# A change to a kernel

A Trainium2 kernel in raw Bass. Each change is traced through the code before it is run; then its result is given, and at the end why.

## The inputs

The reference program's inputs, by name, type and shape:

~~~text
L0_attn_x: float32 [4, 1024, 256]
L0_attn_W0: float32 [256, 256]
L0_attn_A_init: float32 [256, 8]
L0_attn_B_init: float32 [8, 256]
L0_attn_log_lr: float32 [256]
L0_attn_Wq: float32 [256, 256]
L0_attn_Wk: float32 [256, 256]
L0_attn_Wv: float32 [256, 256]
L0_attn_Wo: float32 [256, 256]
L0_attn_Wg: float32 [256, 256]
L0_attn_ln_g: float32 [256]
L0_attn_ln_b: float32 [256]
L0_attn_ls_g: float32 [256]
L0_ffn_gate_w: float32 [16, 256]
L0_ffn_Wg: float32 [16, 512, 256]
L0_ffn_Wu: float32 [16, 512, 256]
L0_ffn_Wd: float32 [16, 256, 512]
L0_ffn_Ws_g: float32 [512, 256]
L0_ffn_Ws_u: float32 [512, 256]
L0_ffn_Ws_d: float32 [256, 512]
L1_attn_gamma: float32 [256]
L1_attn_beta: float32 [256]
L1_attn_Wq: float32 [256, 1024]
L1_attn_Wkv: float32 [256, 2048]
L1_attn_Wo: float32 [1024, 256]
L1_ffn_Wr: float32 [8, 256]
L1_ffn_br: float32 [8]
L1_ffn_Wl1: float32 [8, 256, 1024]
L1_ffn_bl1: float32 [8, 1024]
L1_ffn_Wl2: float32 [8, 512, 256]
L1_ffn_bl2: float32 [8, 256]
L1_ffn_biases_N: float32 [8]
~~~

## The kernel

This version passes the check below. Parts that the changes do not touch are left out, as marked.

~~~python
from contextlib import ExitStack
import numpy as np
import concourse.bass as bass
from concourse import mybir
F32 = mybir.dt.float32
F32R = mybir.dt.float32r
I32 = mybir.dt.int32
U32 = mybir.dt.uint32
ALU = mybir.AluOpType
ACT = mybir.ActivationFunctionType
AX = mybir.AxisListType.X
ds = bass.ds
P = 128
B, T, C = 4, 1024, 256
N = B * T
NT = N // P
KC = C // P
CH = 512
# ... lines 19 to 23 left out
CAP = 2 * T // E0
KF = F0 // P
HEADS, DH = 16, 64
INNER = HEADS * DH
PAIRS = HEADS // 2
TB = T // P
QKV = 3 * 2 * DH
SCALE = DH ** -0.5
# ... lines 32 to 35 left out
class Steps:
    def __init__(self, eng, sem, per_turn=None):
        self.eng, self.sem, self.per_turn = eng, sem, per_turn
# ... lines 39 to 41 left out
    def end(self, turns):
        assert self.k == self.per_turn, (self.k, self.per_turn)
        self.base, self.turn, self.k = self.base + turns * self.per_turn, None, 0
    def done(self, ins):
        ins.then_inc(self.sem, 1)
        self.k += 1
    def wait(self):
        at = self.base + self.k
        self.eng.wait_ge(self.sem, at if self.turn is None else self.turn * self.per_turn + at)
class Scope:
# ... lines 52 to 57 left out
        ps = self.ctx.enter_context(self.nc.psum_tensor(f"{self.name}_ps", [P, 8 * CH], F32))
        self.all_banks = ps[:, :]
        return [ps[:, i * CH:(i + 1) * CH] for i in range(8)]
    def sem(self, name):
        self.held.append(self.nc.alloc_semaphore(f"{self.name}_{name}"))
        return self.held[-1]
# ... lines 64 to 67 left out
    def sems(self, name, n=2):
        return [self.sem(f"{name}{i}") for i in range(n)]
# ... lines 70 to 73 left out
class Norm:
    def __init__(self, s, name):
        self.stats = s.sb(name + "_stats", NT * 6)
        self.mean, self.var, self.rstd, self.t, self.u, self.std = (s.sb(f"{name}_{x}", NT) for x in ("mean", "var", "rstd", "t", "u", "std"))
        self.var_ready, self.std_ready = s.sem(name + "_var_ready"), s.sem(name + "_std_ready")
# ... lines 79 to 106 left out
def normalize(nc, name, d, first):
    with ExitStack() as ctx:
# ... lines 109 to 115 left out
        nx, nh = Norm(s, "nx"), Norm(s, "nh")
# ... lines 117 to 123 left out
        ps = s.banks()
        consts = s.sem("consts")
        x_in = s.sems("x_in", 8)
        dve_steps = s.sem("dve_steps")
        x_added = s.sem("x_added")
        loaded, squashed, gated = s.sems("loaded"), s.sems("squashed"), s.sems("gated")
        stage_ready = s.sems("stage_ready")
        turned_ps = s.sems("turned_ps")
        turned_sb = s.sems("turned_sb")
        stored = s.sems("stored")
        log_ps, log_sb = s.sems("log_ps"), s.sems("log_sb")
        x_stored = s.sem("x_stored")
        logs_stored = s.sem("logs_stored")
        H = NCH // 2
        with nc.Block() as block:
            @block.sync
            def _(sp):
# ... lines 141 to 158 left out
                if not first:
                    with sp.Fori(0, H) as i:
                        for u in range(2):
                            sp.wait_ge(turned_sb[u], KC * H + KC * (i + 1))
                            for c in range(KC):
                                sp.dma_start(d.hT1[c * P:(c + 1) * P, ds(i * T + u * CH, CH)],
# ... lines 165 to 174 left out
            def _(dve):
                st = Steps(dve, dve_steps)
                if first:
                    for g in range(NCH):
                        dve.wait_ge(x_in[g], 16)
                        for t in range(g * TC, (g + 1) * TC):
                            st.done(dve.bn_stats(nx.stats[:, t * 6:t * 6 + 6], x[:, t * C:(t + 1) * C]))
                else:
                    for g in range(NCH):
                        dve.wait_ge(x_in[g], 16)
                    with dve.Fori(0, H) as i:
                        st.loop(i, 2 * (2 + TC))
                        for u in range(2):
# ... lines 188 to 195 left out
                            for t in range(TC):
                                ins = dve.bn_stats(nx.stats[:, ds(i * (2 * TC * 6) + (u * TC + t) * 6, 6)],
                                                   x[:, ds(i * (2 * TC * C) + (u * TC + t) * C, C)])
                                st.done(ins)
                            dve.nop().then_inc(gated[u], 1)
                    st.end(H)
                nx.spread(dve, st)
                nx.invert(dve, st)
                with dve.Fori(0, H) as i:
                    st.loop(i, 2 * 2 * TC)
                    for u in range(2):
                        dve.wait_ge(turned_ps[u], KC * i)
                        dve.wait_ge(stored[u], 16 * i)
                        for t in range(TC):
                            at = i * (2 * TC) + (u * TC + t)
                            ins = dve.tensor_scalar(stage[u][:, t * C:(t + 1) * C], x[:, ds(at * C, C)],
                                                    nx.mean[:, ds(at, 1)], nx.rstd[:, ds(at, 1)], ALU.subtract, ALU.mult)
                            st.done(ins)
                        st.wait()
                        dve.nop().then_inc(stage_ready[u], 1)
# ... lines 216 to 221 left out
                st.done(dve.reciprocal(nx.t[:, :], nx.rstd[:, :]))
                st.wait()
                st.done(dve.tensor_tensor(out=nx.t[:, :], in0=nx.t[:, :], in1=nh.mean[:, :], op=ALU.mult))
                st.done(dve.tensor_tensor(out=nh.rstd[:, :], in0=nx.rstd[:, :], in1=nh.rstd[:, :], op=ALU.mult))
                st.wait()
                st.done(dve.tensor_tensor(out=nh.mean[:, :], in0=nx.t[:, :], in1=nx.mean[:, :], op=ALU.add))
                st.wait()
                with dve.Fori(0, H) as i:
                    st.loop(i, 2 * TC)
                    for u in range(2):
# ... lines 232 to 238 left out
                        dve.nop().then_inc(stage_ready[u], 1)
# ... lines 240 to 265 left out
            def _(act):
# ... lines 267 to 272 left out
                nx.root(act)
# ... lines 274 to 295 left out
def first_layer(nc, d):
    with ExitStack() as ctx:
# ... lines 298 to 303 left out
        pos = s.sb("pos", T)
# ... lines 305 to 310 left out
        work = s.sb("work", T, rows=B * E0)
# ... lines 312 to 320 left out
        ps = s.banks()
        consts, router_in = s.sem("consts"), s.sem("router_in")
        prep, prep_ps = s.sem("prep"), s.sem("prep_ps")
        lr_exp = s.sem("lr_exp")
        rt_ps, rt_dve, rt_act, rows_ps, rows_sb = (s.sem(x) for x in ("rt_ps", "rt_dve", "rt_act", "rows_ps", "rows_sb"))
        picked, picks_ps = s.sem("picked"), s.sem("picks_ps")
        k_ps, v_ps, y_ps, q_ps, g_ps, o_ps, ffn_ps, dn_ps = (s.sem(x) for x in ("k_ps", "v_ps", "y_ps", "q_ps", "g_ps", "o_ps", "ffn_ps", "dn_ps"))
        k_done, y_done, th_done, gel_done, dn_done = (s.sem(x) for x in ("k_done", "y_done", "th_done", "gel_done", "dn_done"))
        v_read, q_read, o_done, hid_done, s_done = (s.sem(x) for x in ("v_read", "q_read", "o_done", "hid_done", "s_done"))
        dve_steps = s.sem("dve_steps")
        xr_in, s_made, s_out, z_out = s.sems("xr_in"), s.sems("s_made"), s.sems("s_out"), s.sems("z_out")
        z_made = s.sems("z_made")
        HB = NCH // 2
        N_CONST = 15
        with nc.Block() as block:
# ... lines 336 to 356 left out
            def _(pe):
                pe.wait_ge(router_in, 32)
                for t in range(NT):
                    b, j = t // TB, t % TB
# ... lines 361 to 368 left out
                for j in range(TB):
                    bank = 6 + j // 4
                    last = pe.transpose(ps[bank][0:B * E0, (j % 4) * P:(j % 4 + 1) * P], probs[:, j * B * E0:(j + 1) * B * E0], ident[:, :])
# ... lines 372 to 374 left out
                def project(bank, w, c, rhs, signal):
                    for k in range(KC):
                        last = pe.matmul(bank, w[:, k * C + c * P:k * C + (c + 1) * P], rhs(k), start=k == 0, stop=k == KC - 1)
                    last.then_inc(signal, 1)
                with pe.Fori(0, HB) as i:
                    for u in range(2):
                        g = i * 2 + u
                        def h(k):
                            return d.hT[:, ds(i * T + k * N + u * CH, CH)]
                        def xn(k):
                            return d.xnT[:, ds(i * T + k * N + u * CH, CH)]
                        def up(f):
                            pair = ps[4 + 2 * (f % 2):6 + 2 * (f % 2)]
                            for w, bank in zip((sg, su), pair):
                                for k in range(KC):
                                    last = pe.matmul(bank, w[:, k * F0 + f * P:k * F0 + (f + 1) * P], xn(k), start=k == 0, stop=k == KC - 1)
# ... lines 391 to 434 left out
            def _(act):
# ... lines 436 to 442 left out
                with act.Fori(0, HB) as i:
                    for u in range(2):
# ... lines 445 to 466 left out
                        act.nop().then_inc(z_made[u], 1)
            @block.vector
            def _(dve):
# ... lines 470 to 494 left out
                with dve.Fori(0, HB) as i:
                    st.loop(i, 2 * (2 * 3 + 4 * KC) + KC)
                    for u in range(2):
# ... lines 498 to 554 left out
                        dve.nop().then_inc(s_made[u], 1)
# ... lines 556 to 558 left out
                dve.nop().then_inc(picked, 1)
# ... lines 560 to 563 left out
def experts(nc, d):
    with ExitStack() as ctx:
# ... lines 566 to 574 left out
        ps = s.banks()
        consts, picked, go = s.sem("consts"), s.sem("picked"), s.sem("go")
        w_in, gathered, scattered = s.sems("w_in"), s.sems("gathered"), s.sems("scattered")
        t_ps, xt_done, ffn_ps, gel_done, hid_done, dn_ps, eo_done = (s.sem(x) for x in ("t_ps", "xt_done", "ffn_ps", "gel_done", "hid_done", "dn_ps", "eo_done"))
        HE = E0 // 2
        with nc.Block() as block:
# ... lines 581 to 595 left out
            def _(pool):
                by_expert = d.slot_row[:, :].rearrange("p (b e) -> p b e", b=B)
                def gather(i, u):
# ... lines 599 to 602 left out
                    pool.sem_inc(go, 1)
# ... lines 604 to 606 left out
                def scatter(i, u):
                    pool.wait_ge(eo_done, B * (i * 2 + u + 1))
                    pool.wait_ge(scattered[1 - u], 16 * B * (i + u))
                    pool.sem_inc(go, 1)
                    for b in range(B):
                        pool.indirect_dma_start(out=d.z, out_offset=bass.IndirectOffsetOnAxis(ap=rows[u][:, b:b + 1], axis=0),
                                                in_=eo[u][:, b * C:(b + 1) * C], in_offset=None,
                                                compute_op=ALU.add).then_inc(scattered[u], 16)
                gather(0, 0)
                with pool.Fori(0, HE - 1) as i:
                    gather(i, 1)
                    scatter(i, 0)
                    gather(i + 1, 0)
                    scatter(i, 1)
                gather(HE - 1, 1)
                scatter(HE - 1, 0)
                scatter(HE - 1, 1)
                for u in range(2):
                    pool.wait_ge(scattered[u], 16 * B * HE)
            @block.tensor
            def _(pe):
                def turn(i, u):
                    e = i * 2 + u
                    pe.wait_ge(gathered[u], 16 * B * (i + 1))
                    pe.wait_ge(xt_done, KC * e)
                    for c in range(KC):
                        for b in range(B):
                            last = pe.transpose(ps[c][:, b * P:(b + 1) * P], xg[u][:, b * C + c * P:b * C + (c + 1) * P], ident[:, :])
                        last.then_inc(t_ps, 1)
                def expert(i, u, follow):
                    e = i * 2 + u
                    pe.wait_ge(xt_done, KC * (e + 1))
                    pe.wait_ge(w_in[u], 48 * (i + 1))
                    for f in range(KF):
                        pe.wait_ge(hid_done, KF * e + max(f - 1, 0))
                        for w, bank in ((wg[u], ps[2 + 2 * (f % 2)]), (wu[u], ps[3 + 2 * (f % 2)])):
                            for k in range(KC):
                                last = pe.matmul(bank, w[:, k * F0 + f * P:k * F0 + (f + 1) * P], xT[u][k][:, :], start=k == 0, stop=k == KC - 1)
                        last.then_inc(ffn_ps, 1)
                    follow()
                    pe.wait_ge(eo_done, B * e)
                    pe.wait_ge(hid_done, KF * (e + 1))
                    for b in range(B):
                        for f in range(KF):
                            last = pe.matmul(ps[6 + b // 2][:, (b % 2) * C:(b % 2 + 1) * C], hid[f][:, b * P:(b + 1) * P],
                                             wd[u][:, f * C:(f + 1) * C], start=f == 0, stop=f == KF - 1)
                        if b % 2:
                            last.then_inc(dn_ps, 1)
                pe.wait_ge(consts, 16)
                turn(0, 0)
                with pe.Fori(0, HE - 1) as i:
                    expert(i, 0, lambda: turn(i, 1))
                    expert(i, 1, lambda: turn(i + 1, 0))
                expert(HE - 1, 0, lambda: turn(HE - 1, 1))
                expert(HE - 1, 1, lambda: None)
            @block.scalar
            def _(act):
                def turned(e, u):
                    for c in range(KC):
                        act.wait_ge(t_ps, KC * e + c + 1)
                        act.activation(xT[u][c][:, :], ps[c], ACT.Copy).then_inc(xt_done, 1)
                def gelus(e):
                    for f in range(KF):
                        act.wait_ge(ffn_ps, KF * e + f + 1)
                        act.activation(gel[f % 2][:, :], ps[2 + 2 * (f % 2)], ACT.Gelu).then_inc(gel_done, 1)
                turned(0, 0)
                with act.Fori(0, HE - 1) as i:
                    for u in range(2):
                        gelus(i * 2 + u)
                        turned(i * 2 + u + 1, 1 - u)
                gelus(E0 - 2)
                turned(E0 - 1, 1)
                gelus(E0 - 1)
            @block.vector
            def _(dve):
                with dve.Fori(0, HE) as i:
                    for u in range(2):
                        e = i * 2 + u
                        for f in range(KF):
                            dve.wait_ge(gel_done, KF * e + f + 1)
                            dve.tensor_tensor(out=hid[f][:, :], in0=gel[f % 2][:, :], in1=ps[3 + 2 * (f % 2)], op=ALU.mult).then_inc(hid_done, 1)
                        dve.wait_ge(scattered[u], 16 * B * i)
                        for b in range(B):
                            if b % 2 == 0:
# ... lines 691 to 696 stand in the diff
BF16 = mybir.dt.bfloat16
def pair_plan(now, follow):
    plan, x = [], 0
    def add(*event):
        plan.append(event)
    def turned_operands(count):
        nonlocal x
        for _ in range(count if follow else 0):
            add("X", x)
            x += 1
    if now:
        for n in range(LAG, UNITS + LAG):
            add("T", n - LAG)
            if n < UNITS:
                add("S", n)
            elif follow:
                add("N", n - UNITS)
            if (n - LAG) // 2 >= 4:
                add("U", n - LAG)
            if follow and n - LAG < TB:
                add("A", n - LAG)
            more = 2 if 9 <= n < 12 or 13 <= n < 16 else 0
            turned_operands(more // 2)
            if n % 4 == 0 and n > 4:
                add("V", n // 4 - 2)
            if n % 4 == 2 and n > 6:
                add("W", n // 4 - 2)
            turned_operands(more // 2)
        add("V", 3)
        add("W", 3)
    else:
        for n in range(TB):
            add("A", n)
        turned_operands(12)
# ... lines 731 to 740 stand in the diff
        s = Scope(nc, "at", ctx)
        h = s.sb("h", KC * T)
        w = [s.sb(f"w{u}", KC * QKV) for u in range(2)]
        wo = s.sb("wo", PAIRS * C)
        cos, sin = s.sb("cos", TB * 2 * DH), s.sb("sin", TB * 4 * DH)
        ident = s.sb("ident", P)
        ident_b, mask_b = s.sb("ident_b", P, BF16), s.sb("mask_b", P, BF16)
        mask = s.sb("mask", P)
        t1, t2, rot = ([s.sb(f"{n}{j}", 4 * DH) for j in range(2)] for n in ("t1", "t2", "rot"))
        parts = s.sb("parts", TB * 12 * DH)
        qT = [[s.sb(f"qT{u}{e}", T, F32R) for e in range(2)] for u in range(2)]
        kT = [[[s.sb(f"kT{u}{e}{o}", T, F32R) for o in range(2)] for e in range(2)] for u in range(2)]
        v = [s.sb(f"v{u}", TB * 2 * DH) for u in range(2)]
        p = [s.sb(f"p{j}", T) for j in range(LAG)]
        pT = [[s.sb(f"pT{j}{e}", (j + 1) * 2 * QW) for e in range(2)] for j in range(4)]
        nmax, rsum = s.sb("nmax", UNITS), s.sb("rsum", UNITS)
# ... lines 757 to 763 stand in the diff
        consts, bf_done = s.sem("consts"), s.sem("bf_done")
        h_in, y_out = s.sem("h_in"), s.sem("y_out")
# ... lines 766 to 779 stand in the diff
                with eng.Fori(0, PAIRS // 2) as i:
                    for u in range(2):
                        act_on(BOTH[0], b * PAIRS + (i * 2 + u), i * 2 + u, u)
                end(b)
            it = (B - 1) * PAIRS
            with eng.Fori(0, PAIRS // 2 - 1) as i:
                for u in range(2):
                    act_on(BOTH[0], i * 2 + (it + u), i * 2 + u, u)
            act_on(BOTH[0], it + PAIRS - 2, PAIRS - 2, 0)
            act_on(LAST[0], it + PAIRS - 1, PAIRS - 1, 1)
# ... lines 790 to 795 stand in the diff
            return parts[:, t * 12 * DH:(t + 1) * 12 * DH].rearrange("p (m o c) -> p m o c", m=4, o=3)
        with nc.Block() as block:
            @block.sync
            def _(sp):
                for dst, src in ((ident, d.ident), (mask, d.mask), (wo, d.w["wo1"]), (cos, d.cos), (sin, d.sin)):
                    sp.dma_start(dst[:, :], src).then_inc(consts, 16)
                def open_sequence(b):
                    for c in range(KC):
                        sp.dma_start(h[:, c * T:(c + 1) * T], d.hT1[c * P:(c + 1) * P, ds(b * T, T)]).then_inc(h_in, 16)
                    sp.wait_ge(h_in, (b + 1) * (16 * KC))
                    for u in range(2):
                        sp.dma_start(w[u][:, :], d.w["qkv"][u * P:(u + 1) * P, :]).then_inc(w_in[u], 16)
                def other_weights(b):
                    with sp.Fori(0, PAIRS // 2 - 1) as i:
                        for u in range(2):
                            sp.wait_ge(qkv_ps, (b * PAIRS + (i * 2 + u + 1)) * TB)
                            sp.dma_start(w[u][:, :], d.w["qkv"][ds(i * (2 * P) + (2 + u) * P, P), :]).then_inc(w_in[u], 16)
                def store(b):
                    sp.wait_ge(y_staged, b + 1)
                    sp.dma_start(d.y[ds(b * T, T), :].rearrange("(t p) c -> p t c", p=P), tiles(y_stage[:, :], TB)).then_inc(y_out, 16)
                open_sequence(0)
                sp.wait_ge(zeros_made, 1)
                for j in range(ZERO_PARTS):
                    sp.dma_start(d.xd[j * TB * P:(j + 1) * TB * P, :].rearrange("(p r) c -> p (r c)", p=P), y_stage[:, :]).then_inc(slots_zeroed, 16)
                with sp.Fori(0, B - 1) as b:
                    other_weights(b)
                    sp.wait_ge(qkv_ps, (b + 1) * (PAIRS * TB))
                    open_sequence(b + 1)
                    store(b)
                other_weights(B - 1)
                store(B - 1)
                sp.wait_ge(slots_zeroed, 16 * ZERO_PARTS)
                sp.wait_ge(y_out, 16 * B)
            @block.tensor
# ... lines 830 to 835 stand in the diff
                    for kind, n, use in plan:
# ... lines 837 to 852 stand in the diff
                            last.then_inc(full[bank], 1)
                        elif kind in "SN":
# ... lines 855 to 862 stand in the diff
                            for at in range(0, width, CH):
                                to = min(at + CH, width)
                                bank = ps[2 * e + at // CH]
                                pe.matmul(bank[:, 0:to - at], qT[x][e][:, t * P:(t + 1) * P], kT[x][e][0][:, at:to], start=True, stop=False)
                                if to == width:
                                    pe.matmul(bank[:, to - at - P:to - at], ident_b[:, :], mask_b[:, :], start=False, stop=False,
                                              skip_group_check=True)
                                last = pe.matmul(bank[:, 0:to - at], qT[x][e][:, t * P:(t + 1) * P], kT[x][e][1][:, at:to], start=False, stop=True)
# ... lines 871 to 885 stand in the diff
                                for e in range(2):
                                    last = pe.matmul(ps[6][e * DH:(e + 1) * DH, skip:QW], v[u][:, (k * 2 + e) * DH:(k * 2 + e + 1) * DH],
# ... lines 888 to 896 stand in the diff
                                                 start=True, stop=True)
                            last.then_inc(full[bank], 1)
                run(pe, act_on)
            @block.scalar
            def _(act):
                act.wait_ge(consts, 16 * 5)
                act.activation(ident_b[:, :], ident[:, :], ACT.Copy).then_inc(bf_done, 1)
                act.activation(mask_b[:, :], mask[:, :], ACT.Copy).then_inc(bf_done, 1)
                def act_on(plan, it, pr, u):
                    r = ring_uses(plan, it)
                    def high(n):
                        act.wait_ge(rot_done, (it + 1) * TB + n + 1)
                        x4 = rot[n % 2][:, :].rearrange("p (m c) -> p m c", m=4).unsqueeze(2).to_broadcast([P, 4, 2, DH])
                        act.activation(tile_parts(n)[:, :, 0:3:2, :].bitcast(F32R), x4, ACT.Copy).then_inc(hi_done, 1)
                    def exp(of, n):
                        act.wait_ge(max_done, of * UNITS + n + 1)
                        act.activation(p[n % LAG][:, 0:(n // 2 + 1) * P], scores(n), ACT.Exp, bias=nmax[:, n:n + 1],
                                       accum_out=rsum[:, n:n + 1]).then_inc(exp_done, 1)
                    for kind, n, use in plan:
                        if kind in "SN":
                            if n >= 1:
                                exp(it if kind == "S" else it + 1, n - 1)
                            elif plan is not FIRST_PLAN[0]:
                                exp(it, UNITS - 1)
                            if n == TB + LAG and plan is not LAST[0]:
                                high(TB - 1)
                        elif kind in "TU":
# ... lines 924 to 932 stand in the diff
                            if n >= 1:
                                high(n - 1)
                            if n == TB - 1 and plan is FIRST_PLAN[0]:
# ... lines 936 to 943 stand in the diff
                            act.wait_ge(o_ps, 4 * it + n + 1)
                            act.activation(oT[:, n * QW:(n + 1) * QW], ps[6][:, 0:QW], ACT.Copy).then_inc(o_done, 1)
                run(act, act_on)
            @block.gpsimd
            def _(pool):
                def act_on(plan, it, pr, u):
                    nx = it + 1
                    def rotate(n):
                        pool.wait_ge(lo_done, nx * TB + max(n - 1, 0))
                        pool.wait_ge(qkv_read, nx * TB + n + 1)
                        pool.tensor_tensor(out=rot[n % 2][:, :], in0=t1[n % 2][:, :], in1=t2[n % 2][:, :], op=ALU.add).then_inc(rot_done, 1)
                    def low(n):
                        pool.wait_ge(hi_done, nx * TB + n + 1)
                        x4 = rot[n % 2][:, :].rearrange("p (m c) -> p m c", m=4)
                        p4 = tile_parts(n)
                        pool.tensor_tensor(out=p4[:, :, 1, :], in0=x4, in1=p4[:, :, 0, :], op=ALU.subtract).then_inc(lo_done, 1)
                    if plan is not LAST[0]:
                        for n in range(TB + 1):
                            if n < TB:
                                rotate(n)
                            if n >= 1:
                                low(n - 1)
                run(pool, act_on)
            @block.vector
            def _(dve):
                dve.wait_ge(consts, 16 * 5)
# ... lines 970 to 977 stand in the diff
                    dve.wait_ge(y_staged, b + 1)
                    dve.memset(y[:, :], 0.0).then_inc(y_zero, 1)
                    dve.wait_ge(y_zero, b + 2)
                def act_on(plan, it, pr, u):
                    r, nx = ring_uses(plan, it), it + 1
                    alone = plan is FIRST_PLAN[0]
                    def invert(of, n):
                        dve.wait_ge(exp_done, of * UNITS + n + 1)
                        dve.reciprocal(rsum[:, n:n + 1], rsum[:, n:n + 1]).then_inc(inv_done, 1)
                        dve.wait_ge(inv_done, of * UNITS + n + 1)
                        buf = p[n % LAG][:, 0:(n // 2 + 1) * P]
                        dve.tensor_scalar(buf, buf, rsum[:, n:n + 1], None, ALU.mult).then_inc(norm_done, 1)
                    for kind, n, use in plan:
                        if kind in "SN":
                            of = it if kind == "S" else nx
                            dve.wait_ge(s_ps, of * UNITS + n + 1)
                            dve.tensor_reduce(out=nmax[:, n:n + 1], in_=scores(n), axis=AX, op=ALU.max, negate=True).then_inc(max_done, 1)
                            if n >= 2:
                                invert(of, n - 2)
                            elif not alone:
                                invert(it, UNITS - 2 + n)
                            if n == UNITS - 1 and plan is LAST[0]:
                                invert(of, n - 1)
                                invert(of, n)
# ... lines 1002 to 1023 stand in the diff
                run(dve, act_on, end)
def route(nc, d):
    with ExitStack() as ctx:
        s = Scope(nc, "rt", ctx)
        W = NT * E1
        ident, before, ones = s.sb("ident", P), s.sb("before", P), s.sb("ones", P)
        logT = s.sb("logT", N, rows=E1)
        br, bias, rank = s.sb("br", E1), s.sb("bias", E1), s.sb("rank", E1)
        tile_no = s.sb("tile_no", SLOT_TILES)
        xn = s.sb("xn", NT * C)
        sc, bi, w, tmp, slot = (s.sb(n, W) for n in ("sc", "bi", "w", "tmp", "slot"))
        m = [s.sb(f"m{k}", W) for k in range(TOP)]
        both, tot, run_ = s.sb("both", W), s.sb("tot", W), s.sb("run", W)
        line = s.sb("line", W)
        top, sums = s.sb("top", NT), s.sb("sums", NT)
        wk = [s.sb(f"wk{k}", NT) for k in range(TOP)]
        cnt, cnt_i, til, end, off = s.sb("cnt", E1), s.sb("cnt_i", E1, I32), s.sb("til", E1), s.sb("end", E1), s.sb("off", E1)
        eid = [s.sb(f"eid{j}", SLOT_TILES) for j in range(2)]
        slot_f = s.sb("slot_f", TOP * NT)
        ps = s.banks()
        consts, log_in, xn_in = s.sem("consts"), s.sem("log_in"), s.sem("xn_in")
        tok_ps, less_max, expd, masks, counted, steps, slots_done, sent = (s.sem(x) for x in (
            "tok_ps", "less_max", "expd", "masks", "counted", "steps", "slots_done", "sent"))
        def te(ap):
            return ap[:, :].rearrange("p (t e) -> p t e", e=E1)
        def et(ap):
            return ap[:, :].rearrange("p (e t) -> p e t", t=NT)
        def over_t(ap):
            return ap[:, :].unsqueeze(1).to_broadcast([P, NT, E1])
        with nc.Block() as block:
            @block.sync
            def _(sp):
                sp.dma_start(logT[:, :], d.logT["n1"]).then_inc(log_in, 16)
                for dst, src in ((ident, d.ident), (before, d.before), (br, d.w["br"]), (bias, d.w["bias"]), (rank, d.rank), (tile_no, d.tile_no)):
                    sp.dma_start(dst[:, :], src).then_inc(consts, 16)
                sp.dma_start(tiles(xn[:, :], NT), d.xn["n1"].rearrange("(t p) c -> p t c", p=P)).then_inc(xn_in, 16)
                for dst, src in ((d.moe_ident, d.ident), (d.moe_w1, d.w["w1"]), (d.moe_w2, d.w["w2"]), (d.moe_b1, d.w["bl1"]), (d.moe_b2, d.w["bl2"])):
                    sp.dma_start(dst[:, :], src).then_inc(d.moe_in, 16)
            @block.gpsimd
            def _(pool):
                pool.wait_ge(xn_in, 16)
                pool.wait_ge(slots_done, 1)
                for k in range(TOP):
                    for t in range(NT):
                        pool.indirect_dma_start(out=d.xd, out_offset=bass.IndirectOffsetOnAxis(ap=d.tok_slot[:, k * NT + t:k * NT + t + 1], axis=0),
                                                in_=xn[:, t * C:(t + 1) * C], in_offset=None).then_inc(sent, 16)
                pool.wait_ge(sent, 16 * TOP * NT)
            @block.tensor
            def _(pe):
                pe.wait_ge(log_in, 16)
                pe.wait_ge(consts, 16 * 6)
                for t in range(NT):
                    last = pe.transpose(ps[0][:, t * E1:(t + 1) * E1], logT[:, t * P:(t + 1) * P], ident[0:E1, 0:E1])
                last.then_inc(tok_ps, 1)
                pe.wait_ge(masks, 1)
                pe.matmul(ps[1][:, 0:W], before[:, :], both[:, :], start=True, stop=True)
                pe.matmul(ps[2][:, 0:W], ones[:, :], both[:, :], start=True, stop=True).then_inc(counted, 1)
            @block.scalar
            def _(act):
                act.wait_ge(less_max, 1)
                act.activation(w[:, :], w[:, :], ACT.Exp).then_inc(expd, 1)
            @block.vector
            def _(dve):
                st = Steps(dve, steps)
                def do(ins):
                    st.done(ins)
                    st.wait()
                dve.wait_ge(tok_ps, 1)
                dve.wait_ge(consts, 16 * 6)
                do(dve.memset(ones[:, :], 1.0))
                do(dve.tensor_tensor(out=te(sc), in0=ps[0][:, 0:W].rearrange("p (t e) -> p t e", e=E1), in1=over_t(br), op=ALU.add))
                st.done(dve.tensor_tensor(out=te(bi), in0=te(sc), in1=over_t(bias), op=ALU.add))
                do(dve.tensor_reduce(out=top[:, :], in_=te(sc), axis=AX, op=ALU.max))
                dve.tensor_tensor(out=te(w), in0=te(sc), in1=bcast(top[:, :], E1), op=ALU.subtract).then_inc(less_max, 1)
                for k in range(TOP):
                    do(dve.tensor_reduce(out=sums[:, :], in_=te(bi), axis=AX, op=ALU.max))
                    do(dve.tensor_tensor(out=te(tmp), in0=te(bi), in1=bcast(sums[:, :], E1), op=ALU.is_equal))
                    do(dve.tensor_tensor(out=te(tmp), in0=te(tmp), in1=over_t(rank), op=ALU.mult))
# ... lines 1102 to 1139 left out
                dve.nop().then_inc(slots_done, 1)
# ... lines 1141 to 1145 left out
def moe(nc, d):
    with ExitStack() as ctx:
# ... lines 1148 to 1154 left out
        ps = s.banks()
        x_in, y_out = s.sems("x_in"), s.sems("y_out")
        xt_ps, xt_done, a_ps, b_ps, a_read, silu_done, b_read, hid_done, ht_ps, ht_done, y_ps, y_done = (s.sem(x) for x in (
# ... lines 1158 to 1160 left out
        assert L % 2 == 0
# ... lines 1162 to 1169 left out
        with nc.Block() as block:
# ... lines 1171 to 1189 left out
            def _(pe):
# ... lines 1191 to 1197 left out
                def step(j, u, first, last_one):
                    e = expert_of(pe, j)
                    def half(o, bank, signal):
                        for k in range(KC):
                            last = pe.matmul(bank, xT[u][:, k * P:(k + 1) * P], w1[:, ds(e * (KC * 2 * H1) + (k * 2 + o) * H1, H1)],
# ... lines 1203 to 1275 left out
def combine(nc, d):
    with ExitStack() as ctx:
# ... lines 1278 to 1280 left out
        gathered, loaded, z_done, th_done, out_done, stored = (s.sems(x) for x in ("gathered", "loaded", "z_done", "th_done", "out_done", "stored"))
        steps = s.sem("steps")
# ... lines 1283 to 1340 left out
def build(nc, d):
    def scratch(name, shape):
        return nc.dram_tensor(name, shape, F32, kind="Internal").ap()
# ... lines 1344 to 1359 left out
    with ExitStack() as kept:
# ... lines 1361 to 1363 left out
        with ExitStack() as weights:
# ... lines 1365 to 1367 left out
            d.moe_in = k.sem("loaded")
# ... lines 1369 to 1371 left out
def kernel(**inputs):
# ... lines 1373 to 1383 left out
    w = {
        "A": a0["A_init"].T, "B": a0["B_init"], "W0": cols(a0["W0"]), "Wo": cols(a0["Wo"].T), "ls": every(a0["ls_g"]),
        "lr": cols(a0["log_lr"][:, None]), "Wk": cols(a0["Wk"].T), "Wv": cols(a0["Wv"].T), "Wq": cols(a0["Wq"].T), "Wg": cols(a0["Wg"].T),
        "Ws_g": cols(f0["Ws_g"].T), "Ws_u": cols(f0["Ws_u"].T), "Ws_d": cols(f0["Ws_d"].T),
        "eg": np.concatenate([cols(m.T) for m in f0["Wg"]]), "eu": np.concatenate([cols(m.T) for m in f0["Wu"]]),
        "ed": np.concatenate([cols(m.T) for m in f0["Wd"]]),
# ... lines 1390 to 1394 left out
    w["qkv"] = np.concatenate([cols(np.concatenate([m[:, p * 2 * DH:(p + 1) * 2 * DH] for m in three], 1)) for p in range(PAIRS)])
    freq = (1.0 / 10000.0 ** (np.arange(0, DH, 2, dtype=np.float32) / DH)).astype(np.float32)
    angle = (np.arange(T, dtype=np.float32)[:, None] * freq[None]).astype(np.float64)
    def rotary(lo, hi, heads):
        head = np.concatenate([lo, hi], 1)
        return each([np.concatenate([head * SCALE] * heads + [head] * heads, 1)[t * P:(t + 1) * P] for t in range(TB)]).astype(np.float32)
    tables = {
        "ident": np.eye(P, dtype=np.float32),
        "pos": every((1.0 / (1.0 + 0.1 * np.log(np.arange(1, T + 1, dtype=np.float64)))).astype(np.float32)),
        "row0": (np.arange(B * E0) // E0 * T).astype(np.float32)[:, None],
        "cos": rotary(np.cos(angle), np.cos(angle), 1), "sin": rotary(-np.sin(angle), np.sin(angle), 2),
        "mask": np.triu(np.full((P, P), -3e38, np.float32), 1),
        "before": np.triu(np.ones((P, P), np.float32), 1),
# ... lines 1408 to 1412 left out
    def given(name, a):
        arrays["in_" + name] = a = np.ascontiguousarray(a)
        return nc.dram_tensor("in_" + name, list(a.shape), mybir.dt.from_np(a.dtype), kind="ExternalInput").ap()
# ... lines 1416 to 1418 left out
    d.gate_w = {"n0": given("gate_w", cols(f0["gate_w"].T)), "n1": given("Wr", cols(f1["Wr"].T))}
# ... lines 1420 to 1423 left out
    d.before, d.rank, d.tile_no = t["before"], t["rank"], t["tile_no"]
    d.out = nc.dram_tensor("out", [N, C], F32, kind="ExternalOutput").ap()
    build(nc, d)
    r = run_bass_kernel_spmd(nc, [arrays], core_ids=[0])
    return r.results[0]["out"].reshape(B, T, C)
~~~

## The check

Each version is built for the chip and then run in the instruction-level simulator with its race detector on. The run must end, and the outputs must be finite and agree with the reference within bounds. A version can fail by a data race, a semaphore race, a deadlock, NaN or inf, wrong values, a read of memory that it has not written, or a refusal by the build. The simulator fills memory that was never written with NaN and refuses most reads of bytes that still belong to an earlier tile.

## Change 1, to the kernel above

~~~diff
--- before.py
+++ after.py
@@ -691,6 +691,7 @@
                                 dve.wait_ge(dn_ps, 2 * e + b // 2 + 1)
                             dve.tensor_scalar(eo[u][:, b * C:(b + 1) * C], ps[6 + b // 2][:, (b % 2) * C:(b % 2 + 1) * C],
                                               d.slot_w[:, ds(b * E0 + e, 1)], None, ALU.mult).then_inc(eo_done, 1)
+RING = 3
 UNITS = 2 * TB
 LAG = 4
 QW = 2 * P
@@ -731,10 +732,10 @@
         for n in range(LAG):
             add("N", n)
     assert x == (12 if follow else 0)
-    out, ring = [], 0
+    out, ring = [], 0 if now else 1
     for kind, n in plan:
         out.append((kind, n, ring))
-        ring += kind in "TUXW"
+        ring += kind in "TUXWA"
     return out, ring
 def attention(nc, d):
     with ExitStack() as ctx:
@@ -757,7 +758,7 @@
         oT = s.sb("oT", T)
         y, y_stage = s.sb("y", TB * C), s.sb("y_stage", TB * C)
         ps = s.banks()
-        ring = [ps[4], ps[5]]
+        ring = [ps[4], ps[5], ps[7]]
         def scores(n):
             at = n % 2 * 2 * CH
             return s.all_banks[:, at:at + (n // 2 + 1) * P]
@@ -766,14 +767,14 @@
         w_in = s.sems("w_in")
         qkv_ps, qkv_read, rot_done, hi_done, lo_done = (s.sem(x) for x in ("qkv_ps", "qkv_read", "rot_done", "hi_done", "lo_done"))
         s_ps, max_done, exp_done, inv_done, norm_done = (s.sem(x) for x in ("s_ps", "max_done", "exp_done", "inv_done", "norm_done"))
-        full, read = s.sems("full"), s.sems("read")
+        full, read = s.sems("full", RING), s.sems("read", RING)
         o_ps, o_done = s.sem("o_ps"), s.sem("o_done")
         y_staged, y_zero = s.sem("y_staged"), s.sem("y_zero")
         zeros_made, slots_zeroed = s.sem("zeros_made"), s.sem("slots_zeroed")
         ZERO_PARTS = SLOTS * C // (P * TB * C)
         FIRST_PLAN, BOTH, LAST = pair_plan(False, True), pair_plan(True, True), pair_plan(True, False)
-        R_FIRST, R_PAIR = FIRST_PLAN[1] // 2, BOTH[1] // 2
-        assert LAST[1] == BOTH[1] - 12 and not BOTH[1] % 2 and not FIRST_PLAN[1] % 2
+        R_FIRST, R_PAIR = FIRST_PLAN[1] // RING, BOTH[1] // RING
+        assert BOTH[1] % RING == 0 and FIRST_PLAN[1] % RING == 0
         def run(eng, act_on, end=lambda b: None):
             act_on(FIRST_PLAN[0], -1, -1, 1)
             with eng.Fori(0, B - 1) as b:
@@ -790,6 +791,8 @@
             end(B - 1)
         def ring_uses(plan, it):
             return 0 if plan is FIRST_PLAN[0] else it * R_PAIR + R_FIRST
+        def used(turns, bank):
+            return (turns + RING - 1 - bank) // RING
         def part(t, m, o):
             return parts[:, ((t * 4 + m) * 3 + o) * DH:((t * 4 + m) * 3 + o + 2) * DH]
         def tile_parts(t):
@@ -830,6 +833,8 @@
             def _(pe):
                 pe.wait_ge(consts, 16 * 5)
                 pe.wait_ge(bf_done, 2)
+                pe.sem_inc(full[0], 1)
+                pe.sem_inc(read[0], 1)
                 def act_on(plan, it, pr, u):
                     r, nx = ring_uses(plan, it), it + 1
                     last_x = max([at for what, _, at in plan if what == "X"], default=0) + 1
@@ -837,16 +842,17 @@
                         if kind == "A":
                             if n == 0:
                                 pe.wait_ge(w_in[1 - u], (it + u) * 8 + 16)
-                            pe.wait_ge(qkv_read, nx * TB + n)
+                            bank = use % RING
+                            pe.wait_ge(read[bank], r + use // RING)
                             for k in range(KC):
-                                last = pe.matmul(ps[7][:, 0:QKV], h[:, k * T + n * P:k * T + (n + 1) * P],
+                                last = pe.matmul(ring[bank][:, 0:QKV], h[:, k * T + n * P:k * T + (n + 1) * P],
                                                  w[1 - u][:, k * QKV:(k + 1) * QKV], start=k == 0, stop=k == KC - 1)
                             last.then_inc(qkv_ps, 1)
                         elif kind == "X":
                             m, half = n % 6, n // 6
                             pe.wait_ge(lo_done, nx * TB + 4 * (half + 1))
-                            bank = use % 2
-                            pe.wait_ge(read[bank], r + use // 2)
+                            bank = use % RING
+                            pe.wait_ge(read[bank], r + use // RING)
                             for t in range(4):
                                 src = part(4 * half + t, m if m < 2 else 2 + (m - 2) // 2, int(m in (3, 5)))
                                 last = pe.transpose(ring[bank][:, t * P:(t + 1) * P], src, ident[:, :])
@@ -855,8 +861,8 @@
                             e, t = n % 2, n // 2
                             of, x = (it, u) if kind == "S" else (nx, 1 - u)
                             if kind == "N" and n == 0:
-                                for bank in range(2):
-                                    pe.wait_ge(read[bank], r + (last_x + 1 - bank) // 2)
+                                for bank in range(RING):
+                                    pe.wait_ge(read[bank], r + used(last_x, bank))
                             if plan is not FIRST_PLAN[0] or n >= 2:
                                 pe.wait_ge(exp_done, of * UNITS + (n - 1))
                             width = (t + 1) * P
@@ -871,15 +877,15 @@
                             last.then_inc(s_ps, 1)
                         elif kind in "TU":
                             pe.wait_ge(norm_done, it * UNITS + n + 1)
-                            bank, k0 = use % 2, 4 * (kind == "U")
-                            pe.wait_ge(read[bank], r + use // 2)
+                            bank, k0 = use % RING, 4 * (kind == "U")
+                            pe.wait_ge(read[bank], r + use // RING)
                             for k in range(k0, min(k0 + 4, n // 2 + 1)):
                                 last = pe.transpose(ring[bank][:, (k - k0) * P:(k - k0 + 1) * P], p[n % LAG][:, k * P:(k + 1) * P], ident[:, :])
                             last.then_inc(full[bank], 1)
                         elif kind == "V":
                             before = max(at for what, of, at in plan if what in "TU" and of <= 4 * n + 3) + 1
-                            for bank in range(2):
-                                pe.wait_ge(read[bank], r + (before + 1 - bank) // 2)
+                            for bank in range(RING):
+                                pe.wait_ge(read[bank], r + used(before, bank))
                             pe.wait_ge(o_done, 4 * it + n)
                             for k in range(2 * (n + 1)):
                                 skip = max(0, k * P - n * QW)
@@ -888,9 +894,9 @@
                                                      pT[n][e][:, k * QW + skip:(k + 1) * QW], start=k == 0, stop=k == 2 * (n + 1) - 1)
                             last.then_inc(o_ps, 1)
                         elif kind == "W":
-                            bank = use % 2
+                            bank = use % RING
                             pe.wait_ge(o_done, 4 * it + n + 1)
-                            pe.wait_ge(read[bank], r + use // 2)
+                            pe.wait_ge(read[bank], r + use // RING)
                             for t in range(2):
                                 last = pe.matmul(ring[bank][:, t * C:(t + 1) * C], oT[:, (2 * n + t) * P:(2 * n + t + 1) * P],
                                                  wo[:, ds(pr * C, C)] if not isinstance(pr, int) else wo[:, pr * C:(pr + 1) * C],
@@ -924,9 +930,9 @@
                             if plan is LAST[0] and kind == "T" and n == UNITS - LAG:
                                 exp(it, UNITS - 1)
                             quarter, q = n // 4, n // 2 % 2
-                            bank, k0 = use % 2, 4 * (kind == "U")
+                            bank, k0 = use % RING, 4 * (kind == "U")
                             k1 = min(k0 + 4, n // 2 + 1)
-                            act.wait_ge(full[bank], r + use // 2 + 1)
+                            act.wait_ge(full[bank], r + use // RING + 1)
                             dst = pT[quarter][n % 2][:, k0 * QW:k1 * QW].rearrange("p (k c) -> p k c", c=QW)[:, :, q * P:(q + 1) * P]
                             act.activation(dst, ring[bank][:, 0:(k1 - k0) * P].rearrange("p (k c) -> p k c", c=P), ACT.Copy).then_inc(read[bank], 1)
                         elif kind == "A":
@@ -936,8 +942,8 @@
                                 high(n)
                         elif kind == "X":
                             m, half = n % 6, n // 6
-                            bank = use % 2
-                            act.wait_ge(full[bank], r + use // 2 + 1)
+                            bank = use % RING
+                            act.wait_ge(full[bank], r + use // RING + 1)
                             dst = qT[1 - u][m] if m < 2 else kT[1 - u][(m - 2) // 2][m % 2]
                             act.activation(dst[:, half * CH:(half + 1) * CH], ring[bank], ACT.Copy).then_inc(read[bank], 1)
                         elif kind == "V":
@@ -970,8 +976,11 @@
                 dve.memset(y_stage[:, :], 0.0).then_inc(zeros_made, 1)
                 dve.memset(y[:, :], 0.0).then_inc(y_zero, 1)
                 def end(b):
-                    for x in range(2):
-                        dve.wait_ge(read[x], (b + 1) * (PAIRS * R_PAIR) + R_FIRST - (6 if isinstance(b, int) else 0))
+                    for x in range(RING):
+                        if isinstance(b, int):
+                            dve.wait_ge(read[x], (B * PAIRS - 1) * R_PAIR + R_FIRST + used(LAST[1], x))
+                        else:
+                            dve.wait_ge(read[x], (b + 1) * (PAIRS * R_PAIR) + R_FIRST)
                     dve.wait_ge(slots_zeroed, 16 * ZERO_PARTS)
                     dve.wait_ge(y_out, b * 16)
                     dve.tensor_copy(y_stage[:, :], y[:, :]).then_inc(y_staged, 1)
@@ -1002,22 +1011,25 @@
                         elif kind == "A":
                             if not alone or n >= 2:
                                 dve.wait_ge(rot_done, nx * TB + (n - 1))
+                            bank = use % RING
                             dve.wait_ge(qkv_ps, nx * TB + n + 1)
-                            dve.tensor_copy(v[1 - u][:, n * 2 * DH:(n + 1) * 2 * DH], ps[7][:, 4 * DH:6 * DH])
+                            dve.tensor_copy(v[1 - u][:, n * 2 * DH:(n + 1) * 2 * DH], ring[bank][:, 4 * DH:6 * DH])
                             dve.tensor_tensor(out=t1[n % 2][:, :].rearrange("p (m e c) -> p m e c", m=2, e=2),
-                                              in0=ps[7][:, 0:4 * DH].rearrange("p (m e c) -> p m e c", m=2, e=2),
+                                              in0=ring[bank][:, 0:4 * DH].rearrange("p (m e c) -> p m e c", m=2, e=2),
                                               in1=cos[:, n * 2 * DH:(n + 1) * 2 * DH].rearrange("p (m c) -> p m c", m=2).unsqueeze(2).to_broadcast([P, 2, 2, DH]),
                                               op=ALU.mult)
                             dve.tensor_tensor(out=t2[n % 2][:, :].rearrange("p (m h c) -> p m h c", m=4, h=2),
-                                              in0=ps[7][:, 0:4 * DH].rearrange("p (m h c) -> p m h c", m=4, h=2)[:, :, ::-1, :],
+                                              in0=ring[bank][:, 0:4 * DH].rearrange("p (m h c) -> p m h c", m=4, h=2)[:, :, ::-1, :],
                                               in1=sin[:, n * 4 * DH:(n + 1) * 4 * DH].rearrange("p (m h c) -> p m h c", m=4, h=2),
                                               op=ALU.mult).then_inc(qkv_read, 1)
+                            dve.wait_ge(qkv_read, nx * TB + n + 1)
+                            dve.nop().then_inc(read[bank], 1)
                         elif kind == "W":
-                            bank = use % 2
+                            bank = use % RING
                             if n == 0:
-                                for x in range(2):
+                                for x in range(RING):
                                     dve.wait_ge(read[x], r)
-                            dve.wait_ge(full[bank], r + use // 2 + 1)
+                            dve.wait_ge(full[bank], r + use // RING + 1)
                             part_y = y[:, n * 2 * C:(n + 1) * 2 * C]
                             dve.tensor_tensor(out=part_y, in0=part_y, in1=ring[bank], op=ALU.add).then_inc(read[bank], 1)
                 dve.wait_ge(y_zero, 1)
~~~

### Trace

1. Hunks in order.
- `RING = 3` is added.
- `pair_plan`: the counter starts at 0 with `now`, else at 1. Kind A now advances it.
- `ring` gains `ps[7]`.
- `full` and `read` become three semaphores each.
- `R_FIRST` and `R_PAIR` divide by 3, with new asserts.
- `used(turns, bank)` is added.
- PE adds one to `full[0]` and one to `read[0]` at start.
- PE A waits on `read[bank]` instead of `qkv_read` and writes `ring[bank]`. X, T, U, V, W and the first N count by three.
- ACT T, U and X count by three.
- DVE `end` has separate bounds for the last sequence.
- DVE A reads `ring[bank]`, waits for `qkv_read`, then a nop increments `read[bank]`. DVE W counts by three.

2. Plan totals. T = 8, so TB = 1024/128 = 8, UNITS = 16, LAG = 4.
- BOTH: T 16; U for n-4 from 8 to 15, 8; A 8; X two at each n in 9, 10, 11, 13, 14, 15, so 12; W for n = 6, 10, 14, 18 gives indices -1, so the guard `n > 6` leaves 10, 14, 18 (W 0, 1, 2), plus W 3, so 4. The sum is 48, and 48/3 gives R_PAIR = 16.
- FIRST: starts at 1, A 8, X 12, ends at 21, so R_FIRST = 7.
- LAST: 16 + 8 + 4 = 28, used only through `used`.
- Both asserts hold, and `x == 12` holds. Nothing stops the build here.

3. `used(turns, bank)` = (turns + 2 - bank)//3. For turns 28: bank 0 gives 10, bank 1 gives 9, bank 2 gives 9, total 28. This is the number of uses below `turns` landing in the bank, as intended. For FIRST with turns 21, each bank has 7, with use 0 of bank 0 fictitious; the start increments by PE supply that one.

4. Bank placement. Scores sit in `all_banks` at offset 0 or 2*CH, width at most 1024, so banks 0 to 3. V accumulates in `ps[6]`. The ring is 4, 5, 7. The A output is QKV = 384 columns of fp32, 1536 bytes, inside one 2 KiB bank. X writes 512 columns, T and U at most 512, W 2*256. All fit, and each A group starts with `start=k == 0` in a bank with no other open group. DVE reads one PSUM input per instruction, with cos or sin in SBUF, which is legal.

5. Does A in FIRST get moving? On PE, A n=0 has use 1, bank 1, r = 0, wait `read[1] >= 0`: passes. n=1, use 2, bank 2, `read[2] >= 0`: passes. n=2, use 3, bank 0, `read[0] >= 1`: met by the PE start increment. n=3, use 4, bank 1, `read[1] >= 1`: needs the DVE nop of n=0. DVE handles A n=0 after `qkv_ps >= 1`, issues copy, t1, t2, waits `qkv_read >= 1`, and the nop raises `read[1]`. The nop is sequencer-only, and the Trainium skill (PSUM, engine vs sequencer instructions) warns that it does not prove completion; the preceding `dve.wait_ge(qkv_read, nx * TB + n + 1)` closes that for t2, and VectorE's queue is strict FIFO for the two before. A through n=7 (use 8, bank 2, `read[2] >= 2`) is satisfiable.

6. Can different incrementers of `read[0]` meet one wait? PE's 1 comes before PE's own wait for 1. The nop for use 3 can only follow the matmul for use 3, and the one for use 6 that matmul's wait for 2. The values are ordered through the FIRST A's. No ambiguous wait appears there.

7. Read counts after the FIRST A's: bank 0 had uses 3 and 6, so `read[0]` = 1 + 2 = 3. Bank 1 had uses 1, 4, 7: 3. Bank 2 had 2, 5, 8: 3. This agrees with use//3 = 3 for uses 9, 10, 11.

8. Now `full`, whose consumers are ACT T, U, X and DVE W. What raises it? PE start: `pe.sem_inc(full[0], 1)`. X, T, U and W: `last.then_inc(full[bank], 1)`. And A ends in
`last.then_inc(qkv_ps, 1)`
followed at once by `elif kind == "X":`. The DVE A branch raises `qkv_read` and `read[bank]`, not `full`. The hunk covers this branch without a gap, so no hidden line can raise it for A. Does any consumer count A uses? All wait for `r + use // RING + 1`, where `use` includes the A's.

9. The first X in FIRST by hand. n=0, use 9, bank 0. PE waits `lo_done >= 4`. ACT walks its own A entries first: `high(n - 1)` at n = 1..7, and the printed `high(n)` for the final tile; Pool's low follows `hi_done`; so `lo_done` reaches 8. PE waits `read[0] >= 3`, true, transposes, and `full[0]` becomes 1 + 1 = 2. ACT: `act.wait_ge(full[0], 0 + 9 // 3 + 1)` = 4. The value is 2.

10. Can later PE work raise it to 4? X n=1, use 10, bank 1: `full[1]` = 1. X n=2, use 11, bank 2: `full[2]` = 1. X n=3, use 12, bank 0: PE waits `read[0] >= 4`. `read[0]` is 3, and the fourth is the ACT read of use 9, which is the instruction held at `full[0] >= 4`. PE is in order and holds there, ACT holds for ever. DVE has no X work in FIRST and goes on to the first S of BOTH, waiting on `s_ps`, which PE never raises. Pool finishes the rotations and waits in its next pair. SP waits for `qkv_ps` or for sequence results. There is no other source of `full[0]`.

11. Is this schedule dependent? The counts are fixed; 2 is the most `full[0]` can hold with use 12 blocked. The single padding increment on `full[0]` covers only the fictitious use 0, not the two real A uses 3 and 6.

12. Remaining places, briefly. The last-sequence bound in `end`: it = 31, r = 31*16 + 7, plus `used(28, x)`, consistent for `read`. The intermediate bound (b+1)*8*16 + 7 is consistent. V's `before` and N's `last_x` now count A uses as well, also consistent for `read`. DVE W at n = 0 waits `read[x] >= r`, which is the total of earlier plans. None of this is reached.

13. Weighing. The `read` side balances, operands and space raise nothing, and no race is seen before the stall. The fault met first, and certain on every schedule, is the first X of the first plan: ACT waits for `full[0]` to be 4 while it stops at 2, and PE then waits on `read[0]`. The forecast is a deadlock in the attention phase.

Verdict before the run: it deadlocks (chance of passing: 3 in 100).

### Result

The version deadlocked.

~~~text
DeadlockException: Deadlock detected!
simulate(): machine quiescent with 34 timeline(s) still parked — deadlock:
  core 0 I-10388: parked on SemWait { wait: SyncWait { sync_type: semaphore, id: 106, ant_name: Some("at_qkv_ps"), wait_mode: sem_ge_reg, wait_value: None, wait_reg: Some("SP_tmp_3128") }, receive_overhead_ns: 0 }
  core 0 I-3262: parked on SemWait { wait: SyncWait { sync_type: semaphore, id: 119, ant_name: Some("at_read0"), wait_mode: sem_ge_imm, wait_value: Some(4), wait_reg: None }, receive_overhead_ns: 29 }
  core 0 I-5832: parked on SemWait { wait: SyncWait { sync_type: semaphore, id: 116, ant_name: Some("at_full0"), wait_mode: sem_ge_imm, wait_value: Some(4), wait_reg: None }, receive_overhead_ns: 8 }
[cut]
~~~

## Trying a fix

Steps 8 to 10 found it: instruction I-5832 waits for `at_full0` at 4, I-3262 for `at_read0` at 4; the message is cut after the third wait. Every A use must raise `full[bank]`, whichever plan it is in, so PE's A branch is the place.

~~~diff
--- before.py
+++ after.py
@@ -849,4 +849,5 @@
                                                  w[1 - u][:, k * QKV:(k + 1) * QKV], start=k == 0, stop=k == KC - 1)
                             last.then_inc(qkv_ps, 1)
+                            pe.sem_inc(full[bank], 1)
                         elif kind == "X":
                             m, half = n % 6, n // 6
~~~

`full[0]` now holds 1 + 2 before use 9, whose transpose makes it 4; each bank ends the first plan at 7 and gains 16 per pair. The sequencer may add before the A matmul completes, but no wait on `full` guards A data, and PE's wait on `read[bank]` orders the addition after the previous use. A second fault in the mixed ring of later pairs is the remaining risk; the counts of `read` balance. Chance of passing: 85 in 100.

The patched version passed the check.

The pass confirms the cause and the count; the patched version was not run on a chip. The patch cures the fault and gives up no part of the change. "PE's A branch is the place" is too strong: the vector engine's A branch could raise `full[bank]` before its `read[bank]` nop. "gains 16 per pair" leaves out the last pair, whose 28 uses add 10, 9 and 9.

## Why change 1 failed

The rule is the code's own arithmetic: readers of `full` wait for `r + use // RING + 1`, so every counted use has to raise `full` of its bank once. Before the change A used `ps[7]` outside the ring and did not advance the count, so the counts agreed. A chip would hang as well, since the same increments are missing there; not run.

The trace in hindsight. Steps 8 to 10 decided it. The message prints the two awaited values of 4; it does not print the 2 that `full[0]` holds.

One side claim in step 10 is false: DVE "goes on to the first S of BOTH". The first plan ends with `for n in range(LAG): add("N", n)`, so DVE stops at N 0 of the first plan, waiting for `s_ps` of 1. The deadlock is unaffected. Step 2's "T = 8" is false too: `T` is 1024, and `TB` is the 8 that its sums use.

The recounts of steps 2 and 3 hold. The patch leaves the `read` bounds of step 12 as they were, and the patched version ran to its end. The verdict rested on no left-out line, and no second fault showed.

To carry over. When a new kind of use joins a ring whose waits are computed from a shared use count, check that each such use raises both the full and the read semaphore of its bank. Test the first wait of an older kind after it by recounting the increments.
